# A change to a kernel

A Trainium2 kernel in raw Bass. Each change is traced through the code before it is run; then its result is given, and at the end why.

## The inputs

The reference program's inputs, by name, type and shape:

~~~text
L0_attn_a_x: float32 [4, 512, 256]
L0_attn_a_log_decay: float32 [16]
L0_attn_a_Wq: float32 [256, 256]
L0_attn_a_Wk: float32 [256, 256]
L0_attn_a_Wv: float32 [256, 256]
L0_attn_a_Wo: float32 [256, 256]
L0_attn_a_Wg1: float32 [256, 16]
L0_attn_a_Wg2: float32 [16, 256]
L0_attn_a_norm_w: float32 [256]
L0_attn_b_Wq: float32 [256, 256]
L0_attn_b_Wk: float32 [256, 64]
L0_attn_b_Wv: float32 [256, 64]
L0_attn_b_Wout: float32 [256, 256]
L0_ffn_gate_weight: float32 [32, 256]
L0_ffn_gate_up_proj: float32 [32, 192, 256]
L0_ffn_down_proj: float32 [32, 256, 96]
~~~

## The kernel

This version passes the check below. Parts that the changes do not touch are left out, as marked.

~~~python
from contextlib import ExitStack, contextmanager
import concourse.bass as bass
import numpy as np
from concourse import mybir
F32 = mybir.dt.float32
F32R = mybir.dt.float32r
I32 = mybir.dt.int32
U32 = mybir.dt.uint32
ALU = mybir.AluOpType
ACT = mybir.ActivationFunctionType
AX = mybir.AxisListType
P = 128
B, N, D = 4, 512, 256
TT = N // P
NT = B * TT
KD = D // P
H, HD = 16, 16
KV = 4
G = H // KV
PAD = 32
E, TOPK, KEEP = 32, 8, 0.8
INTER = 96
QKV = D + 2 * KV * HD
ROW = D + 2 * E
# ... lines 25 to 29 left out
STORED = DUMMY + E * P
PARTS_AT = 212960
# ... lines 32 to 37 left out
AREA = 4 * TT * H * HD + TT * QKV + 3 * 4 * TT * KV * HD
# ... lines 39 to 42 left out
    def sem(name):
        given.append(nc.alloc_semaphore(name))
        return given[-1]
# ... lines 46 to 48 left out
class Area:
    def __init__(self, nc, ctx, name, columns):
        ctx.enter_context(nc.sbuf_tensor(name, [P, columns], F32))
        self.nc, self.name, self.end = nc, name, nc.sbuf_base
        self.start = self.end - 4 * columns
class Placer:
    def __init__(self, area, use):
        self.area, self.use, self.at = area, use, area.start
    def take(self, name, shape, dt):
        size = int(np.prod(shape[1:])) * 4
        v = self.area.nc.alloc_sbuf_tensor_at(f"{self.use}_{name}", shape, dt, offset=self.at)
        self.at += (size + 31) // 32 * 32
        assert self.at <= self.area.end
        return v
def loaded_parts(nc, ctx, name, shape):
    hi = ctx.enter_context(nc.sbuf_tensor(f"{name}_hi", shape, F32R))
    area = Area(nc, ctx, f"{name}_area", int(np.prod(shape[1:])))
    return Parts(hi, Placer(area, name).take("lo", shape, F32R)), Placer(area, name).take("raw", shape, F32)
class Steps:
    def __init__(self, eng, sem, base=0):
        self.eng, self.sem, self.base, self.n = eng, sem, base, 0
# ... lines 70 to 74 left out
class Parts:
    def __init__(self, hi, lo):
        self.hi, self.lo = hi, lo
    def __getitem__(self, i):
        return Parts(self.hi[i], self.lo[i])
def product(nc, out, stationary, moving, start, stop):
    pairs = [(s, m, sp, mp) for s, m in zip(stationary, moving) for sp, mp in PASSES]
    for i, (s, m, sp, mp) in enumerate(pairs):
        last = nc.tensor.matmul(out, s.hi if sp == "hi" else s.lo, m.hi if mp == "hi" else m.lo,
# ... lines 84 to 90 stand in the diff
    HT2 = TT // 2
    W = HT2 * P
# ... lines 93 to 99 stand in the diff
            return ctx.enter_context(nc.sbuf_tensor(f"a_{n}", shape, dt))
        def sem(n):
            return signal(f"a_{n}")
        def parts(n, shape):
            return Parts(sb(n + "_hi", shape, F32R), sb(n + "_lo", shape, F32R))
# ... lines 105 to 110 left out
        norm_w = sb("norm_w", [P, D])
        ld_heads = sb("ld_heads", [P, H])
        ld_rows = sb("ld_rows", [P, KD])
        gap = sb("gap", [P, P])
# ... lines 115 to 121 stand in the diff
        k_decay = sb("k_decay", [P, H])
# ... lines 123 to 129 stand in the diff
        v_pad = sb("v_pad", [P, TT, H, PAD])
        g1 = sb("g1", [P, W])
# ... lines 132 to 138 stand in the diff
        o_t = sb("o_t", [P, 2, N])
        og = sb("og", [P, 2, D])
        sq = sb("sq", [P, D])
        ss = sb("ss", [P, H])
# ... lines 143 to 146 left out
        og_t = parts("og_t", [P, KD, P])
        norm = Norm(nc, sb, signal, "a_ln", xn, HT2)
        vec = sem("vec")
        early_loaded, const_loaded, late_loaded = sem("early_loaded"), sem("const_loaded"), sem("late_loaded")
        w_hi_done, w_lo_done = sem("w_hi_done"), sem("w_lo_done")
        k_left_done, decay_raw, decay_done = sem("k_left_done"), sem("decay_raw"), sem("decay_done")
        v_zero, root_set = sem("v_zero"), sem("root_set")
        q_ready, q_sb, k_ready, k_sb = sem("q_ready"), sem("q_sb"), sem("k_ready"), sem("k_sb")
# ... lines 155 to 163 stand in the diff
        scaled, normed = sem("scaled"), sem("normed")
        og_turned, og_hi, og_lo = sem("og_turned"), sem("og_hi"), sem("og_lo")
        y_ready, y_added = sem("y_ready"), sem("y_added")
        bank_front, banks_route, bank_y, bank_turned = 0, [ps[:, 1, :]] * 4, 2, 3
        bank_s, bank_o, bank_kv = 4, 6, 7
        ident_loaded = sem("ident_loaded")
        early = [(w_qkv, w_qkv_raw, d["Wqkv"]), (w_g1, w_g1_raw, d["Wg1"])]
# ... lines 171 to 177 stand in the diff
        def exists(chunk):
            return not isinstance(chunk, int) or 0 <= chunk < NT
        def first(b):
            return isinstance(b, int) and b == 0
        def last(b):
            return isinstance(b, int) and b == B - 1
        def batches(body):
            for b in range(B):
                body(b)
        def steps_at(unit):
            for f in range(B - 1):
                step = unit - (f + 1) * UNITS - FINAL
                if 0 <= step < routing.STEPS:
                    yield step, f
        def scatters_at(unit):
            for f in range(B - 1):
                at = 2 * (unit - (f + 1) * UNITS - FINAL - routing.PLACED)
# ... lines 195 to 197 left out
        def next_half(u, b):
            nth = u // STEPS_AHEAD + 1
            return 2 * b + nth, nth % 2
        def front_of(s, g):
# ... lines 202 to 207 stand in the diff
            return X[:, bass.ds(b * TT + h * HT2, HT2), :]
        def split_loaded(eng, loads, loaded):
            eng.wait_ge(loaded, 16 * len(loads))
            for w, raw, _ in loads:
# ... lines 212 to 218 left out
        def _(sp):
            first_loads(sp, 0)
            sp.dma_start(ident[:, :], d["ident"]).then_inc(ident_loaded, 16)
            for _, raw, src in early:
                sp.dma_start(raw[:, :, :], src.rearrange("p (k n) -> p k n", k=KD)).then_inc(early_loaded, 16)
            for dst, src in consts:
                sp.dma_start(dst[:, :], src).then_inc(const_loaded, 16)
# ... lines 226 to 231 stand in the diff
                x = [xt[:, k, :] for k in range(KD)]
                front, alone = front_of(s, g), isinstance(g, int) and g == 0
                if s == 1:
                    if some(g):
                        pe.wait_ge(kv_sb, HT2 * g)
                    for k in range(KD):
                        norm.turn(pe, g, k, ident, front[:, k * W:(k + 1) * W])
                if s in (2, 3):
# ... lines 240 to 242 left out
                    elif not alone:
                        pe.wait_ge(q_sb, g + 1)
# ... lines 245 to 254 left out
                if s in (5, 7):
                    t = (s - 5) // 2
                    if alone:
                        pe.wait_ge(q_sb if t == 0 else g1_sb, 1)
                    else:
                        pe.wait_ge(g1_sb if t == 0 else gate_sb, g + 1)
                    product(nc, front, [xt[:, k, t * P:(t + 1) * P] for k in range(KD)],
                            [w_qkv[:, k, D:3 * D] for k in range(KD)], True, True).then_inc(kv_ready, 1)
                if s == 6:
# ... lines 264 to 266 left out
                    else:
                        pe.wait_ge(kv_sb, HT2 * g + 1)
                    for t in range(HT2):
                        ins = nc.tensor.matmul(front[:, t * D:(t + 1) * D], g1[:, t * P:(t + 1) * P], w_g2[:, :],
                                               start=True, stop=True)
# ... lines 272 to 287 stand in the diff
                if some((TT - 1) * b + n):
                    pe.wait_ge(outer_masked, (TT - 1) * b + n)
                for m in range(KD):
                    ins = nc.tensor.matmul(ps[:, bank_kv, m * HH * PAD:(m + 1) * HH * PAD],
                                           k_dec[:, n % 2, m * P:(m + 1) * P],
                                           v_pad[:, n, m * HH:(m + 1) * HH, :], start=True, stop=True)
                ins.then_inc(outer_ready, 1)
            def output(i, b):
                n, q = i // QUADS, i % QUADS
                c = TT * b + n
                if q == 0:
                    pe.wait_ge(kv_sb, c + 1)
# ... lines 300 to 305 left out
                    if n >= 1:
                        pe.wait_ge(dec_ready, 2 * (c + 1))
# ... lines 308 to 312 left out
                pe.wait_ge(weight_ready, UNITS * b + i + 1)
# ... lines 314 to 358 left out
            def route(unit):
                for step, f in steps_at(unit):
                    if (step, f) == (0, 0):
                        pe.wait_ge(tables_loaded, 16 * routing.TABLES)
                    routing.tensor(pe, step, f, banks_route)
            pe.wait_ge(ident_loaded, 16)
            for s in range(STEPS_AHEAD):
                if s == 6:
                    pe.wait_ge(const_loaded, 16 * len(consts))
                project(s, 0)
            batches(body)
            output(UNITS - 1, B - 1)
            for u in range(UNITS, UNITS + DRAIN):
                finish(u // QUADS, u % QUADS, B - 1)
                route(UNITS * (B - 1) + u)
        @block.scalar
        def _(act):
            def project(s, g, h):
                front, cols = front_of(s, g), slice(h * W, (h + 1) * W)
                if s == 1:
                    act.wait_ge(norm.turned, KD * (g + 1))
                    nc.scalar.copy(xt.hi[:, :, :],
# ... lines 381 to 388 stand in the diff
                                         ACT.Silu).then_inc(k_sb, 1)
                if s == 4:
                    act.wait_ge(g1_ready, g + 1)
                    nc.scalar.copy(g1[:, :], front[:, 0:W]).then_inc(g1_sb, 1)
                if s in (5, 7):
                    t = (s - 5) // 2
                    act.wait_ge(kv_ready, HT2 * g + t + 1)
                    nc.scalar.activation(k_tok[:, HT2 * h + t, :], front[:, 0:D], ACT.Silu)
                    nc.scalar.activation(v_pad[:, HT2 * h + t, :, 0:HD],
                                         front[:, D:2 * D].rearrange("p (h e) -> p h e", e=HD),
                                         ACT.Silu).then_inc(kv_sb, 1)
                if s == 6:
                    act.wait_ge(gate_ready, g + 1)
                    nc.scalar.activation(gate[:, HT2 * h:HT2 * (h + 1), :],
                                         front.rearrange("p (t n) -> p t n", t=HT2),
                                         ACT.Sigmoid).then_inc(gate_sb, 1)
            def finish(n, q, b):
                c = TT * b + n
                if q == 0 and exists(c - 1):
                    act.wait_ge(o_ready, c)
                    if some(c - 2):
                        act.wait_ge(o_turned, c - 2)
                    nc.scalar.copy(o_t[:, (n - 1) % 2, :], ps[:, bank_o, :]).then_inc(o_sb, 1)
                if q == 3 and exists(c - 2):
                    act.wait_ge(og_turned, c - 1)
                    if some(c - 2):
# ... lines 415 to 434 stand in the diff
                        project(u % STEPS_AHEAD, g, h)
                    route(UNITS * b + u)
            def route(unit):
                for step, f in steps_at(unit):
                    routing.scalar(act, step, f, banks_route)
            split_loaded(act, early, early_loaded)
            for s in range(STEPS_AHEAD):
                project(s, 0, 0)
                if s == 1:
                    act.wait_ge(const_loaded, 16 * len(consts))
                    for h in range(H):
                        ins = nc.scalar.activation(decay[:, h, :], gap[:, :], ACT.Exp, scale=ld_heads[:, h:h + 1])
                    ins.then_inc(decay_raw, 1)
                    for m in range(KD):
                        nc.scalar.activation(q_decay[:, m, :], ahead[:, :], ACT.Exp, scale=ld_rows[:, m:m + 1])
                    act.wait_ge(k_left_done, 1)
                    nc.scalar.activation(k_decay[:, :], k_left[:, :], ACT.Exp)
                    nc.scalar.activation(chunk_decay[:, :], ld_rows[:, :], ACT.Exp,
                                         scale=float(P)).then_inc(decay_raw, 1)
                    act.wait_ge(v_zero, 1)
            split_loaded(act, late, late_loaded)
            batches(body)
            for u in range(UNITS, UNITS + DRAIN):
                finish(u // QUADS, u % QUADS, B - 1)
# ... lines 459 to 475 stand in the diff
                    heads = slice(q * HH, (q + 1) * HH)
                    pool.wait_ge(ms_ready, c - 1)
                    if some(c - 2):
# ... lines 479 to 481 left out
                if q == 2 and exists(c - 1):
                    pool.wait_ge(og_ready, c)
                    if some(c - 1):
                        pool.wait_ge(ss_ready, c - 1)
                    nc.gpsimd.tensor_tensor(sq[:, :], og[:, (n - 1) % 2, :], og[:, (n - 1) % 2, :],
# ... lines 487 to 496 stand in the diff
                    route(UNITS * b + u)
            def route(unit):
                for step, f in steps_at(unit):
                    routing.gpsimd(pool, step, f)
                for f, k in scatters_at(unit):
                    routing.scatter(pool, f, k, xs_dram)
            norm.exponent(pool)
            routing.exponent(pool)
            nc.gpsimd.memset(root[:, :], -0.5).then_inc(root_set, 1)
# ... lines 506 to 513 stand in the diff
                route(UNITS * (B - 1) + u)
        @block.vector
        def _(dve):
            def statistics(g, h, b):
# ... lines 518 to 520 left out
            def project(s, g, h, b):
                if s == 0:
                    norm.scale(dve, g, x_half(g, h, b))
                if s == 1:
                    dve.wait_ge(norm.hi_ready, KD * (g + 1))
                    nc.vector.tensor_tensor(xt.lo[:, :, :], front_of(s, g).rearrange("p (k n) -> p k n", k=KD),
                                            xt.hi[:, :, :].bitcast(F32), ALU.subtract).then_inc(norm.lo_ready, KD)
            def decayed(n, b):
                c = TT * b + n
                dve.wait_ge(kv_sb, c + 1)
                dve.wait_ge(q_sb, 2 * b + n // HT2 + 1)
                if some(c - 1):
                    dve.wait_ge(o_ready, c - 1)
                nc.vector.tensor_tensor(k_dec[:, n % 2, :].rearrange("p (h e) -> p h e", e=HD),
                                        k_tok[:, n, :].rearrange("p (h e) -> p h e", e=HD),
                                        k_decay[:, :, None].broadcast_to([P, H, HD]),
                                        ALU.mult).then_inc(dec_ready, 1)
                nc.vector.tensor_tensor(q_dec[:, n % 2, :, :], q_t[:, :, n * P:(n + 1) * P], q_decay[:, :, :],
                                        ALU.mult).then_inc(dec_ready, 1)
# ... lines 540 to 548 stand in the diff
                    dve.wait_ge(o_ready, TT * b)
                    dve.wait_ge(state_ready, (TT - 2) * b)
                if n >= 1 and some((TT - 2) * b + n - 1):
                    dve.wait_ge(state_ready, (TT - 2) * b + n - 1)
                dst = state[:, 1, :, :] if n == 0 else outer[:, :, :]
                ins = nc.vector.tensor_tensor(dst, ps[:, bank_kv, :].rearrange("p (m c) -> p m c", m=KD),
                                              diagonal[:, None, :].broadcast_to([P, KD, HH * PAD]), ALU.mult)
# ... lines 556 to 566 left out
            def finish(n, q, b):
# ... lines 568 to 576 left out
                if q == 1 and exists(c - 1):
                    dve.wait_ge(o_turned, c)
                    dve.wait_ge(gate_sb, 2 * b + (n - 1) // HT2 + 1)
                    if some(c - 2):
                        dve.wait_ge(normed, c - 2)
                    src = ps[:, bank_turned, :].rearrange("p (h e) -> p h e", e=PAD)[:, :, 0:HD]
                    nc.vector.tensor_tensor(og[:, (n - 1) % 2, :].rearrange("p (h e) -> p h e", e=HD), src,
                                            gate[:, (n - 1) % TT, :].rearrange("p (h e) -> p h e", e=HD),
                                            ALU.mult).then_inc(og_ready, 1)
                if q == 2 and exists(c - 2):
                    rows = og[:, n % 2, :].rearrange("p (h e) -> p h e", e=HD)
                    dve.wait_ge(rrms_ready, 2 * (c - 1))
                    nc.vector.tensor_tensor(rows, rows, rrms[:, :, None].broadcast_to([P, H, HD]),
                                            ALU.mult).then_inc(scaled, 1)
# ... lines 591 to 593 left out
                    nc.vector.tensor_tensor(og_norm[:, :], og[:, n % 2, :], norm_w[:, :], ALU.mult).then_inc(normed, 1)
                if q == 3 and exists(c - 1):
                    dve.wait_ge(sq_ready, c)
                    nc.vector.tensor_reduce(ss[:, :], sq[:, :].rearrange("p (h e) -> p h e", e=HD),
                                            AX.X, ALU.add).then_inc(ss_ready, 1)
# ... lines 599 to 601 left out
                    nc.vector.tensor_scalar(ms[:, :], ss[:, :], 1.0 / HD, 1e-5, ALU.mult, ALU.add).then_inc(ms_ready, 1)
            def route(unit):
                for step, f in steps_at(unit):
                    if step == 0:
                        dve.wait_ge(y_added, TT * (f + 1))
                    if (step, f) == (0, 0):
                        dve.wait_ge(tables_loaded, 16 * routing.TABLES)
                    routing.vector(dve, step, f, banks_route)
            def body(b):
                for u in range(UNITS):
# ... lines 612 to 623 left out
                    if u % STEPS_AHEAD == STEPS_AHEAD - 1 and not last(b):
                        if first(b) and u < STEPS_AHEAD:
                            dve.wait_ge(x_loaded[1], 16)
# ... lines 627 to 631 left out
            dve.wait_ge(x_loaded[0], 16)
# ... lines 633 to 637 left out
            dve.wait_ge(const_loaded, 16 * len(consts))
            nc.vector.tensor_scalar(k_left[:, :], ld_heads[:, :], left[:, 0:1], None,
                                    ALU.mult).then_inc(k_left_done, 1)
            dve.wait_ge(decay_raw, 2)
            nc.vector.tensor_tensor(decay[:, :, :], decay[:, :, :], causal[:, None, :].broadcast_to([P, H, P]),
                                    ALU.mult).then_inc(decay_done, 1)
# ... lines 644 to 649 left out
class Norm:
    def __init__(self, nc, take, signal, name, xn, tiles=TT):
        def sb(n, shape):
            return take(f"{name}_{n}", shape, F32)
        def sem(n):
            return signal(f"{name}_{n}")
        self.nc, self.xn, self.tiles = nc, xn, tiles
# ... lines 657 to 685 left out
    def scale(self, eng, f, x):
# ... lines 687 to 689 left out
        for t in range(self.tiles):
            self.nc.vector.tensor_scalar(self.xn[:, t, :], x[:, t, :], self.mean_var[:, t, 0:1],
                                         self.rstd[:, t:t + 1], ALU.subtract, ALU.mult).then_inc(self.xn_ready, 1)
# ... lines 693 to 698 left out
    def high(self, eng, f, k, xt, bank):
        eng.wait_ge(self.turned, KD * f + k + 1)
        self.nc.scalar.copy(xt.hi[:, k, :], bank[:, 0:self.tiles * P]).then_inc(self.hi_ready, 1)
# ... lines 702 to 723 left out
class Routing:
    STEPS = 15
    PLACED = 13
    RINGS = 2
    ALL = TT * TOPK
    def __init__(self, nc, take, signal, name, X, ident, tables, rows, xt, tab, pads, index):
        def sb(n, shape, dt=F32):
            return take(f"{name}_{n}", shape, dt)
        def sem(n):
            return signal(f"{name}_{n}")
        self.nc, self.X, self.ident, self.tables = nc, X, ident, tables
        self.rows, self.xt, self.tab, self.pads, self.index = rows, xt, tab, pads, index
# ... lines 736 to 764 left out
        self.before = sb("before", [P, TT + 1, E])
# ... lines 766 to 785 left out
        self.row = sb("row", [P, 1])
# ... lines 787 to 794 left out
        self.scattered = [sem(f"scattered{f}") for f in range(B)]
# ... lines 796 to 822 left out
        nc, ps = self.nc, banks
# ... lines 824 to 851 left out
    def scalar(self, act, step, f, banks):
        nc = self.nc
        if step in (4, 5):
            k = step - 4
            act.wait_ge(self.turned, KD * f + k + 1)
            nc.scalar.copy(self.xt[:, k, :], banks[k]).then_inc(self.xt_ready, 1)
# ... lines 858 to 860 left out
    def vector(self, dve, step, f, banks):
# ... lines 862 to 875 left out
        if step == 2:
# ... lines 877 to 879 left out
            rows = self.x_rows(f)
            for t in range(TT):
                nc.vector.tensor_scalar(rows[:, t, 0:D], self.X[:, f * TT + t, :], self.mean_var[:, t, 0:1],
                                        self.rstd[:, t:t + 1], ALU.subtract, ALU.mult).then_inc(self.xn_ready, 1)
# ... lines 884 to 902 left out
        if step == 8:
# ... lines 904 to 907 left out
            src = tables.carry[:, :] if f == 0 else self.before[:, TT, :]
# ... lines 909 to 977 left out
        for n, (after, tiles) in enumerate(PHASES):
# ... lines 979 to 1071 left out
class Results:
    RING = 2
    FOLDS = TOPK.bit_length() - 1
    def __init__(self, nc, sem, X, ys, slots, parts, y_dram):
        self.nc, self.X, self.ys, self.slots, self.parts, self.y_dram = nc, X, ys, slots, parts, y_dram
# ... lines 1077 to 1087 left out
    def scatter(self, pool, u):
        i = self.at(u)
        for j in range(2):
            self.nc.gpsimd.indirect_dma_start(
                self.y_dram, bass.IndirectOffsetOnAxis(self.slots[:, i, j:j + 1].bitcast(U32), 0), self.ys[:, i, j, :],
                None, bounds_check=NT * P * TOPK - 1, oob_is_err=False).then_inc(self.scattered[i], 16)
    def load(self, sp, t):
        if t >= self.RING:
            sp.wait_ge(self.added, t - self.RING + 1)
        rows = self.y_dram[t * P * TOPK:(t + 1) * P * TOPK, :].rearrange("(p r) n -> p r n", r=TOPK)
        sp.dma_start(self.parts[:, t % self.RING, :, :], rows).then_inc(self.loaded[t % self.RING], 16)
    def add(self, dve, t):
        dve.wait_ge(self.loaded[t % self.RING], 16 * (t // self.RING + 1))
        parts, left = self.parts[:, t % self.RING, :, :], TOPK
# ... lines 1102 to 1106 left out
        self.nc.vector.tensor_tensor(self.X[:, t, :], self.X[:, t, :], parts[:, 0, :], ALU.add).then_inc(self.added, 1)
def experts(nc, ident, ps, name, routing, w_gu, w_d, xs_dram, results, steps_at, scatters_at, results_at, loads_at,
            adds_at, out_rows, wait_weights):
    RING = 8
    PAIRS = TILES // 2
    LAST = len(PHASES) - 1
    GU = 2 * INTER
# ... lines 1114 to 1117 left out
    with ExitStack() as ctx:
        signal = ctx.enter_context(signals(nc))
        def sb(n, shape, dt=F32):
            return ctx.enter_context(nc.sbuf_tensor(f"{name}_{n}", shape, dt))
        def sem(n):
            return signal(f"{name}_{n}")
# ... lines 1124 to 1148 left out
        def _(sp):
            def load(i):
# ... lines 1151 to 1163 left out
                sp.dma_start(xs[:, u % RING, j, :], xs_dram[bass.ds(row, P), :]).then_inc(loaded[u % RING], 16)
# ... lines 1165 to 1179 left out
            def store(t):
                sp.wait_ge(results.added, t + 1)
                sp.dma_start(out_rows[:, t, :], results.X[:, t, :]).then_inc(out_stored, 16)
# ... lines 1183 to 1191 left out
            if out_rows is not None:
                for t in range(NT - results.RING, NT):
                    store(t)
                sp.wait_ge(out_stored, 16 * NT)
# ... lines 1196 to 1249 left out
        def _(act):
# ... lines 1251 to 1255 left out
            def silu(u):
# ... lines 1257 to 1259 left out
                src = ps[:, bank_gu[u % 2], 0:2 * GU].rearrange("p (j n) -> p j n", j=2)[:, :, 0:INTER]
                nc.scalar.activation(gate[:, u % 2, :, :], src, ACT.Silu).then_inc(silu_done, 1)
# ... lines 1262 to 1276 left out
        def _(dve):
            def gated(u):
# ... lines 1279 to 1284 left out
                nc.vector.tensor_tensor(h[:, u % 2, :, 0:INTER], up, gate[:, u % 2, :, :],
                                        ALU.mult).then_inc(h_ready, 1)
# ... lines 1287 to 1321 left out
def attention(nc, X, ident, ps, d, area, routing, xs_dram, results, load_down):
    PAIRS = H // 2
    SRC = 4 * HD
    GROUP = TT * 2
    UNITS = KV * GROUP
    ROT = D + KV * HD
    HEADS = H + KV
    LAG = 2
    RING = LAG + 1
    LATE = 6
    with ExitStack() as ctx:
        signal = ctx.enter_context(signals(nc))
        def sb(n, shape, dt=F32):
            return ctx.enter_context(nc.sbuf_tensor(f"b_{n}", shape, dt))
        def sem(n):
            return signal(f"b_{n}")
# ... lines 1338 to 1343 left out
        xt = Parts(sb("xt_hi", [P, KD, N], F32R), sb("xt_lo", [P, KD, N], F32R))
# ... lines 1345 to 1354 left out
        q_t = sb("q_t", [P, PAIRS, N], F32R)
        k_t = sb("k_t", [P, 2 * KV, N], F32R)
# ... lines 1357 to 1367 left out
        vec, const_loaded, zeroed, root_set = sem("vec"), sem("const_loaded"), sem("zeroed"), sem("root_set")
# ... lines 1369 to 1387 left out
        consts = [(w_out_raw[:, :, :].rearrange("p k n -> p (k n)"), d["Wout"]),
# ... lines 1389 to 1398 left out
        def last(b):
            return isinstance(b, int) and b == B - 1
# ... lines 1401 to 1442 left out
        def _(sp):
            sp.dma_start(w_qkv_raw[:, :], d["WqkvB"]).then_inc(w_loaded, 16)
            for dst, src in consts:
                sp.dma_start(dst, src).then_inc(const_loaded, 16)
# ... lines 1447 to 1450 left out
            sp.wait_ge(q_turned, PAIRS * B)
            sp.wait_ge(k_turned, PAIRS * B)
            sp.wait_ge(v_copied, KV * B)
            load_down(sp)
        @block.tensor
        def _(pe):
# ... lines 1457 to 1474 left out
            def turn(f, i):
# ... lines 1476 to 1487 left out
                for t in range(TT):
                    rows = q_stack[:, t * H + 2 * i:t * H + 2 * i + 2, :].rearrange("p r c -> p (r c)")
# ... lines 1490 to 1492 left out
                for t in range(TT):
                    src = k_stack[:, t * KV + g, (1 - low) * SRC:(1 - low) * SRC + P]
# ... lines 1495 to 1534 left out
            def turn_heads(y, b):
                if y == 0:
                    pe.wait_ge(head_ready, KV * (b + 1))
                if last(b):
                    pe.wait_ge(exp_done, UNITS * B)
# ... lines 1540 to 1566 left out
            def body(b, more):
                for u in range(UNITS):
# ... lines 1569 to 1581 left out
                    for step, f in steps_at(u, b):
                        if step == 4:
                            pe.wait_ge(qkv_sb, TT * min(b + 2, B))
# ... lines 1585 to 1597 left out
        def _(act):
# ... lines 1599 to 1619 left out
            def q_out(f, i):
                act.wait_ge(q_turned, PAIRS * f + i + 1)
                nc.scalar.copy(q_t[:, i, :], ps[:, turn_bank(f, i), :]).then_inc(q_parts, 1)
# ... lines 1623 to 1630 left out
            def body(b, more):
                for u in range(UNITS):
# ... lines 1633 to 1646 left out
                    nc.scalar.activation(probs[:, u % RING, :, :], ps[:, 2 * (u % 2):2 * (u % 2) + 2, :], ACT.Exp,
                                         scale=float(HD) ** -0.5).then_inc(exp_done, 1)
# ... lines 1649 to 1652 left out
            act.wait_ge(const_loaded, 16 * len(consts))
# ... lines 1654 to 1662 left out
        def _(pool):
            def prepare(slot, f):
                if slot == 1 and not first(f):
                    norm.invert(pool, f)
                if 11 <= slot < 11 + TT:
                    t = slot - 11
                    pool.wait_ge(qkv_sb, TT * f + t + 1)
                    nc.gpsimd.tensor_tensor(squares[:, t, :], raw[:, t, 0:ROT], raw[:, t, 0:ROT],
                                            ALU.mult).then_inc(squares_done, 1)
# ... lines 1672 to 1700 left out
        def _(dve):
            half = HD // 2
            def rotate(t, f, steps):
                def table(v, o, n):
                    return v[:, t, None, o:o + n].broadcast_to([P, HEADS, n])
                rows, cos_term, sin_term = (v[:, t, 0:ROT].rearrange("p (h e) -> p h e", e=HD)
                                            for v in (raw, term1, term2))
                if first(f) and t == 0:
                    dve.wait_ge(const_loaded, 16 * len(consts))
# ... lines 1710 to 1718 left out
            def prepare(slot, f, done):
# ... lines 1720 to 1744 left out
                if slot == 17:
                    dve.wait_ge(rrms_ready, f + 1)
                    nc.vector.tensor_tensor(raw_q, raw_q, rrms[:, 0, :, None].broadcast_to([P, TT, D]), ALU.mult)
                    nc.vector.tensor_tensor(raw_k, raw_k, rrms[:, 1, :, None].broadcast_to([P, TT, KV * HD]),
                                            ALU.mult).then_inc(rotated, 1)
# ... lines 1750 to 1772 left out
            def k_out(f, i):
                dve.wait_ge(k_turned, PAIRS * f + i + 1)
                nc.vector.tensor_copy(k_t[:, i, :], ps[:, turn_bank(f, i) + 1, :]).then_inc(k_parts, 1)
# ... lines 1776 to 1780 left out
            def normalise(g, b):
# ... lines 1782 to 1787 left out
                nc.vector.tensor_tensor(by_head(heads[:, :, :])[:, :, g * G:(g + 1) * G, :], values[:, :, :, 0:HD],
                                        rsum[:, :, :, None].broadcast_to([P, TT, G, HD]),
                                        ALU.mult).then_inc(head_ready, 1)
# ... lines 1791 to 1849 left out
def program(nc, d, out):
    x_rows = d["x"].rearrange("b (t p) n -> p (b t) n", p=P)
    out_rows = out.rearrange("b (t p) n -> p (b t) n", p=P)
    with ExitStack() as ctx:
        signal = ctx.enter_context(signals(nc))
        def sb(n, shape, dt=F32):
            return ctx.enter_context(nc.sbuf_tensor(n, shape, dt))
        X = sb("X", [P, NT, D])
        ident = sb("ident", [P, P])
        ps = ctx.enter_context(nc.psum_tensor("ps", [P, 8, N], F32))
        w_gu = sb("w_gu", [P, KD, WIDE])
        area = Area(nc, ctx, "area", AREA)
        w_d = {use: Placer(area, use).take("w_d", [P, E * D], F32) for use in ("f", "g")}
        tables = Tables(nc, sb)
        rows = sb("route_rows", [P, Routing.RINGS, TT, ROW])
# ... lines 1865 to 1868 left out
        xs_dram = nc.dram_tensor("expert_rows", (STORED, ROW), F32, kind="Internal").ap()
        y_dram = nc.dram_tensor("result_rows", (NT * P * TOPK, D), F32, kind="Internal").ap()
        slots = sb("result_slots", [P, RESULTS, 2], I32)
        ys = nc.alloc_sbuf_tensor_at("ys", [P, RESULTS, 2, D], F32, offset=RESULTS_AT)
        parts = nc.alloc_sbuf_tensor_at("parts", [P, Results.RING, TOPK, D], F32, offset=PARTS_AT)
        x_loaded = [signal(f"x_loaded{i}") for i in range(2)]
        tables_loaded, pad_loaded = signal("tables_loaded"), signal("pad_loaded")
# ... lines 1876 to 1883 left out
        def load_down(sp, use):
            sp.dma_start(w_d[use][:, :], d["Wdown"]).then_inc(down_loaded[use], 16)
        def first_loads(sp, part):
            if part == 0:
                sp.dma_start(X[:, 0:TT, :], x_rows[:, 0:TT, :]).then_inc(x_loaded[0], 16)
                return
            sp.dma_start(X[:, TT:NT, :], x_rows[:, TT:NT, :]).then_inc(x_loaded[1], 16)
            for dst, src in loads:
# ... lines 1892 to 1898 stand in the diff
        def steps_at(u):
            if u < Routing.STEPS:
                yield u, B - 1
        def scatters_at(u, scattered):
            left = (Routing.ALL - scattered) // 2
            if u < left:
                yield B - 2, scattered + 2 * u
                yield B - 2, scattered + 2 * u + 1
            at = 2 * (u - Routing.PLACED)
            if left <= u and 0 <= at < Routing.ALL:
                yield B - 1, at
# ... lines 1910 to 1932 left out
        for use in ("f", "g"):
            with signals(nc) as of_routing, ExitStack() as held:
                def take(n, shape, dt=F32):
                    return held.enter_context(nc.sbuf_tensor(n, shape, dt))
                routing = Routing(nc, take, of_routing, f"{use}_route", X, ident, tables, rows, route_xt, tab, pads,
# ... lines 1938 to 1944 stand in the diff
                    scattered = 18
                final = use == "g"
                experts(nc, ident, ps, use, routing, w_gu, w_d[use], xs_dram, results, steps_at,
                        lambda u: scatters_at(u, scattered), lambda u: results_at(u, scattered, final),
# ... lines 1949 to 1951 left out
def halves(w):
    return np.ascontiguousarray(w.reshape(KD, P, -1).transpose(1, 0, 2).reshape(P, -1))
def columns(w, n):
    out = np.zeros((w.shape[0], n), w.dtype)
    out[:, :w.shape[1]] = w
    return out
def constants():
# ... lines 1959 to 1967 left out
    c["iota"] = i.astype(f)[:, None].copy()
    c["first_row"] = np.broadcast_to((np.arange(E) * ROOM + 1).astype(f), (P, E)).copy()
    c["carry"] = c["first_row"] * (i == 0).astype(f)[:, None]
    j = np.arange(NT)
    c["whole"] = np.broadcast_to((P * (j + 1)).astype(f), (P, NT)).copy()
    c["part"] = np.broadcast_to((P * j + 1).astype(f), (P, NT)).copy()
    c["dummy"] = (DUMMY + P * np.maximum(i - 2 * E, 0)).astype(f)[:, None].copy()
    c["shift"] = (P * i).astype(f)[:, None] - c["dummy"]
    c["first"] = c["first_row"] - f(1)
    c["expert"] = np.broadcast_to(np.tile(np.arange(E), CLASSES).astype(f), (P, CLASSES * E)).copy()
    c["pad_rows"] = np.zeros((P, ROW), f)
# ... lines 1979 to 1986 stand in the diff
    for name, v in (("sin", np.concatenate([-sin, sin], 1)), ("cos", np.concatenate([cos, cos], 1))):
        c[name] = v.reshape(TT, P, HD).transpose(1, 0, 2).reshape(P, -1).astype(f)
    return {k: np.ascontiguousarray(v) for k, v in c.items()}
def layout(v):
    a = {"x": v["L0_attn_a_x"]}
    p = "L0_attn_a_"
    a["Wqkv"] = halves(np.concatenate([v[p + "Wq"], v[p + "Wk"], v[p + "Wv"]], 1))
# ... lines 1994 to 1996 left out
    a["norm_w"] = np.broadcast_to(v[p + "norm_w"], (P, D))
# ... lines 1998 to 2018 left out
~~~

## The check

Each version is built for the chip and then run in the instruction-level simulator with its race detector on. The run must end, and the outputs must be finite and agree with the reference within bounds. A version can fail by a data race, a semaphore race, a deadlock, NaN or inf, wrong values, a read of memory that it has not written, or a refusal by the build. The simulator fills memory that was never written with NaN and refuses most reads of bytes that still belong to an earlier tile.

## Change 1, to the kernel above

~~~diff
--- before.py
+++ after.py
@@ -84,7 +84,7 @@
                                 start=start and i == 0, stop=stop and i == len(pairs) - 1,
                                 skip_group_check=True)
     return last
-def lightning(nc, X, ident, ps, d, routing, xs_dram, tables_loaded, first_loads, x_loaded):
+def lightning(nc, X, ident, ps, d, area, routing, xs_dram, tables_loaded, first_loads, load_down, x_loaded):
     HH = H // KD
     QUADS = H // 4
     UNITS = QUADS * TT
@@ -93,7 +93,6 @@
     STEPS_AHEAD = UNITS // 2
     DRAIN = 11
     FINAL = 2 * QUADS + 2
-    BY_ACT = 40
     with ExitStack() as ctx:
         signal = ctx.enter_context(signals(nc))
         def sb(n, shape, dt=F32):
@@ -115,7 +114,7 @@
         causal = sb("causal", [P, P])
         ahead = sb("ahead", [P, P])
         left = sb("left", [P, 1])
-        head_rows = sb("head_rows", [P, HH])
+        parity = sb("parity", [P, 2])
         diagonal = sb("diagonal", [P, HH * PAD])
         decay = sb("decay", [P, H, P])
         q_decay = sb("q_decay", [P, KD, P])
@@ -123,7 +122,8 @@
         k_left = sb("k_left", [P, H])
         chunk_decay = sb("chunk_decay", [P, KD])
         xn = sb("xn", [P, HT2, D])
-        xt = parts("xt", [P, KD, W])
+        early_only = Placer(area, "a")
+        xt = Parts(early_only.take("xt_hi", [P, KD, W], F32R), early_only.take("xt_lo", [P, KD, W], F32R))
         q_t = sb("q_t", [P, KD, N])
         k_t = sb("k_t", [P, KD, N])
         k_tok = sb("k_tok", [P, TT, D])
@@ -132,7 +132,7 @@
         gate = sb("gate", [P, TT, D])
         k_dec = sb("k_dec", [P, 2, D])
         q_dec = sb("q_dec", [P, 2, KD, P])
-        q_mask = sb("q_mask", [P, 2, 4, P])
+        q_par = sb("q_par", [P, KD, 2, N])
         weights = sb("weights", [P, 2, 4, P])
         state = sb("state", [P, 2, KD, HH * PAD])
         outer = sb("outer", [P, KD, HH * PAD])
@@ -155,9 +155,8 @@
         kv_ready, kv_sb = sem("kv_ready"), sem("kv_sb")
         g1_ready, g1_sb = sem("g1_ready"), sem("g1_sb")
         gate_ready, gate_sb = sem("gate_ready"), sem("gate_sb")
-        dec_ready, mask_ready = sem("dec_ready"), sem("mask_ready")
+        dec_ready = sem("dec_ready")
         score_ready, weight_ready = sem("score_ready"), sem("weight_ready")
-        mask_copied = sem("mask_copied")
         outer_ready, outer_masked, state_ready = sem("outer_ready"), sem("outer_masked"), sem("state_ready")
         o_ready, o_sb, o_turned, og_ready = sem("o_ready"), sem("o_sb"), sem("o_turned"), sem("og_ready")
         sq_ready, ss_ready, ms_ready, rrms_ready = sem("sq_ready"), sem("ss_ready"), sem("ms_ready"), sem("rrms_ready")
@@ -171,7 +170,7 @@
         late = [(w_o, w_o_raw, d["Wo"])]
         consts = [(w_g2, d["Wg2"]), (norm_w, d["norm_w"]), (ld_heads, d["ld_heads"]), (ld_rows, d["ld_rows"]),
                   (gap, d["gap"]), (causal, d["causal"]), (ahead, d["ahead"]), (left, d["left"]),
-                  (head_rows, d["head_rows"]), (diagonal, d["diagonal"])]
+                  (parity, d["parity"]), (diagonal, d["diagonal"])]
         block = ctx.enter_context(nc.Block())
         def some(count):
             return not isinstance(count, int) or count > 0
@@ -202,6 +201,8 @@
             if isinstance(g, int) and g == 0:
                 return ps[:, (bank_front, bank_y, bank_turned)[(s - 1) % 3], :]
             return ps[:, bank_front, :]
+        def scores_of(q, r):
+            return ps[:, bank_s + r, q % 2 * 2 * P:(q % 2 + 1) * 2 * P]
         def is_next(u, b):
             return not (last(b) and u >= STEPS_AHEAD)
         def x_half(g, h, b):
@@ -226,6 +227,8 @@
             for _, raw, src in late:
                 sp.dma_start(raw[:, :, :], src.rearrange("p (k n) -> p k n", k=KD)).then_inc(late_loaded, 16)
             first_loads(sp, 1)
+            sp.wait_ge(kv_sb, NT)
+            load_down(sp)
         @block.tensor
         def _(pe):
             def project(s, g):
@@ -272,16 +275,16 @@
                     ins.then_inc(gate_ready, 1)
             def scores(i, b):
                 n, q = i // QUADS, i % QUADS
-                if UNITS * b + i < BY_ACT:
-                    pe.wait_ge(mask_ready, UNITS * b + i + 1)
-                else:
-                    pe.wait_ge(mask_copied, UNITS * b + i - BY_ACT + 1)
                 if q == 0 and n % HT2 == 0:
+                    pe.wait_ge(q_sb, 2 * b + n // HT2 + 1)
                     pe.wait_ge(k_sb, 2 * b + n // HT2 + 1)
                 if some(UNITS * b + i - 1):
                     pe.wait_ge(weight_ready, UNITS * b + i - 1)
-                nc.tensor.matmul(ps[:, bank_s + q % 2, :], k_t[:, q // 2, n * P:(n + 1) * P],
-                                 q_mask[:, q % 2, :, :], start=True, stop=True).then_inc(score_ready, 1)
+                for r in range(2):
+                    rows = slice(P // 2 * (q % 2) + P // 4 * r, P // 2 * (q % 2) + P // 4 * (r + 1))
+                    ins = nc.tensor.matmul(scores_of(q, r), k_t[rows, q // 2, n * P:(n + 1) * P],
+                                           q_par[rows, q // 2, :, n * P:(n + 1) * P], start=True, stop=True)
+                ins.then_inc(score_ready, 1)
             def outer_product(n, b):
                 pe.wait_ge(dec_ready, 2 * (TT * b + n) + 1)
                 pe.wait_ge(kv_sb, TT * b + n + 1)
@@ -381,8 +384,11 @@
                                    front.rearrange("p (k n) -> p k n", k=KD)).then_inc(norm.hi_ready, KD)
                 if s == 2:
                     act.wait_ge(q_ready, g + 1)
-                    nc.scalar.activation(q_t[:, :, cols], front.rearrange("p (m n) -> p m n", m=KD),
-                                         ACT.Silu).then_inc(q_sb, 1)
+                    src = front.rearrange("p (m n) -> p m n", m=KD)
+                    nc.scalar.activation(q_t[:, :, cols], src, ACT.Silu)
+                    for j in range(2):
+                        ins = nc.scalar.activation(q_par[:, :, j, cols], src, ACT.Silu, scale=parity[:, j:j + 1])
+                    ins.then_inc(q_sb, 1)
                 if s == 3:
                     act.wait_ge(k_ready, g + 1)
                     nc.scalar.activation(k_t[:, :, cols], front.rearrange("p (m n) -> p m n", m=KD),
@@ -415,20 +421,8 @@
                         act.wait_ge(y_ready, c - 2)
                     nc.scalar.copy(og_t.hi[:, :, :],
                                    ps[:, bank_y, 0:D].rearrange("p (k n) -> p k n", k=KD)).then_inc(og_hi, 1)
-            def mask(unit):
-                if BY_ACT <= unit < B * UNITS:
-                    u = unit % UNITS
-                    n, q = u // QUADS, u % QUADS
-                    if q == 0 and n % HT2 == 0:
-                        act.wait_ge(q_sb, 2 * (unit // UNITS) + n // HT2 + 1)
-                    act.wait_ge(score_ready, unit - 1)
-                    for j in range(4):
-                        ins = nc.scalar.activation(q_mask[:, q % 2, j, :], q_t[:, q // 2, n * P:(n + 1) * P], ACT.Copy,
-                                                   scale=head_rows[:, (q % 2) * 4 + j:(q % 2) * 4 + j + 1])
-                    ins.then_inc(mask_copied, 1)
             def body(b):
                 for u in range(UNITS):
-                    mask(UNITS * b + u + 1)
                     finish(u // QUADS, u % QUADS, b)
                     if is_next(u, b):
                         g, h = next_half(u, b)
@@ -459,17 +453,6 @@
                 route(UNITS * (B - 1) + u)
         @block.gpsimd
         def _(pool):
-            def mask(u, b):
-                if UNITS * b + u >= BY_ACT:
-                    return
-                n, q = u // QUADS, u % QUADS
-                if q == 0 and n % HT2 == 0:
-                    pool.wait_ge(q_sb, 2 * b + n // HT2 + 1)
-                if some(UNITS * b + u - 1):
-                    pool.wait_ge(score_ready, UNITS * b + u - 1)
-                src = q_t[:, q // 2, n * P:(n + 1) * P][:, None, :].broadcast_to([P, 4, P])
-                rows = head_rows[:, (q % 2) * 4:(q % 2) * 4 + 4][:, :, None].broadcast_to([P, 4, P])
-                nc.gpsimd.tensor_tensor(q_mask[:, q % 2, :, :], src, rows, ALU.mult).then_inc(mask_ready, 1)
             def finish(n, q, b):
                 c = TT * b + n
                 if q in (0, 1) and exists(c - 2):
@@ -487,10 +470,6 @@
                                             ALU.mult).then_inc(sq_ready, 1)
             def body(b):
                 for u in range(UNITS):
-                    if u + 1 < UNITS:
-                        mask(u + 1, b)
-                    elif not last(b):
-                        mask(0, b + 1)
                     finish(u // QUADS, u % QUADS, b)
                     if u % STEPS_AHEAD == STEPS_AHEAD - 1 and not last(b):
                         norm.invert(pool, 2 * b + u // STEPS_AHEAD + 2)
@@ -506,8 +485,6 @@
             pool.wait_ge(root_set, 1)
             norm.invert(pool, 0)
             norm.invert(pool, 1)
-            pool.wait_ge(const_loaded, 16 * len(consts))
-            mask(0, 0)
             batches(body)
             for u in range(UNITS, UNITS + DRAIN):
                 finish(u // QUADS, u % QUADS, B - 1)
@@ -540,9 +517,10 @@
             def weigh(u, b):
                 q = u % QUADS
                 dve.wait_ge(score_ready, UNITS * b + u + 1)
-                nc.vector.tensor_tensor(weights[:, q % 2, :, :],
-                                        ps[:, bank_s + q % 2, :].rearrange("p (j c) -> p j c", j=4),
-                                        decay[:, 4 * q:4 * q + 4, :], ALU.mult).then_inc(weight_ready, 1)
+                nc.vector.tensor_tensor(weights[:, q % 2, :, :].rearrange("p (r j) c -> p r (j c)", r=2),
+                                        ps[:, bank_s:bank_s + 2, q % 2 * 2 * P:(q % 2 + 1) * 2 * P],
+                                        decay[:, 4 * q:4 * q + 4, :].rearrange("p (r j) c -> p r (j c)", r=2),
+                                        ALU.mult).then_inc(weight_ready, 1)
             def own_blocks(n, b):
                 dve.wait_ge(outer_ready, (TT - 1) * b + n + 1)
                 if n == 0 and not first(b):
@@ -1892,7 +1870,6 @@
                 sp.dma_start(dst, src).then_inc(tables_loaded, 16)
             sp.dma_start(tables.pad_rows[:, :], d["pad_rows"]).then_inc(pad_loaded, 16)
             sp.dma_start(w_gu[:, :, :], d["Wgu"].rearrange("p (k n) -> p k n", k=KD)).then_inc(gu_loaded, 16)
-            load_down(sp, "f")
             sp.wait_ge(pad_loaded, 16)
             sp.dma_start(xs_dram[DUMMY:STORED, :].rearrange("(b p) n -> p b n", p=P),
                          tables.pad_rows[:, None, :].broadcast_to([P, E, ROW])).then_inc(dummy_stored, 16)
@@ -1938,7 +1915,8 @@
                                   index)
                 results = Results(nc, lambda n: signal(f"{use}_result_{n}"), X, ys, slots, parts, y_dram)
                 if use == "f":
-                    lightning(nc, X, ident, ps, d, routing, xs_dram, tables_loaded, first_loads, x_loaded)
+                    lightning(nc, X, ident, ps, d, area, routing, xs_dram, tables_loaded, first_loads,
+                              lambda sp: load_down(sp, "f"), x_loaded)
                     scattered = 8
                 else:
                     attention(nc, X, ident, ps, d, area, routing, xs_dram, held_results, lambda sp: load_down(sp, "g"))
@@ -1979,8 +1957,8 @@
     c["pad_rows"][:, D + E:] = NOWHERE
     t = np.arange(TT)
     c["slot"] = (TOPK * (t[None, :] * P + i[:, None]) - TOPK * t[None, :] - 1).astype(f)
-    c["head_rows"] = (i[:, None] // HD == np.arange(P // HD)[None, :]).astype(f)
-    c["diagonal"] = np.repeat(c["head_rows"], PAD, axis=1)
+    c["parity"] = (i[:, None] // HD % 2 == np.arange(2)[None, :]).astype(f)
+    c["diagonal"] = np.repeat((i[:, None] // HD == np.arange(P // HD)[None, :]).astype(f), PAD, axis=1)
     scale = f(10000.0) ** (np.arange(0, HD, 2, dtype=f) / f(HD))
     angle = np.arange(N, dtype=f)[:, None] * (f(1.0) / scale)[None, :]
     sin, cos = np.sin(angle), np.cos(angle)
~~~

### Trace

1. Hunks in order.
- `lightning(...)` gains `area` and `load_down`; `BY_ACT` goes.
- `head_rows` [P, 8] becomes `parity` [P, 2].
- `xt` moves from its own SBUF to the start of `area`.
- `q_mask` [P,2,4,P] becomes `q_par` [P,KD,2,N].
- `mask_ready` and `mask_copied` go; `consts` keeps ten entries.
- `scores_of(q, r)` is new: bank 4+r, 256 columns chosen by `q % 2`.
- SP gains `sp.wait_ge(kv_sb, NT)` and `load_down(sp)`; `first_loads` loses its `load_down`.
- `scores` issues two 32-row matmuls.
- ACT step 2 issues three Silus before `q_sb`.
- The ACT and Pool masks go, with Pool's `const_loaded` wait.
- `weigh` reads banks 4 and 5 together.
- The host constants `parity` and `diagonal` are rebuilt.

2. Space. Here KD=2, W=256, N=512. Removed: `q_mask` 2·4·128·4 = 4096 B, and the two `xt` parts 2·(2·256·4) = 4096 B. Added: `q_par` 2·2·512·4 = 8192 B. `head_rows` was 32 B and `parity` is 8 B. Net growth is not positive. `area` has 4096+1536+3072 = 8704 columns, so both 2048 B `xt` parts fit. Closed.

3. Can `w_d` land in `area` while `xt` is live? `load_down` follows `sp.wait_ge(kv_sb, NT)`, with NT=16. ACT raises `kv_sb` once at s=5 and once at s=7 in each half, and there are 8 halves, so 16 is reached at s=7 of the last half. That Silu follows `act.wait_ge(kv_ready, HT2 * g + t + 1)`, which is 16 for g=7, t=1. `kv_ready` is raised by the last matmul of `product(...)`, the last reader of `xt`. Step 6 reads `g1`. The Trainium skill's TensorE page states that matmuls start and end in program order, so earlier readers are finished too. The ACT and DVE writes of `xt` precede those reads. The wait closes it.

4. Does that SP wait hang? In the printed SP order it follows `first_loads(sp, 1)`, so every input load of the block, the dummy store included, is already issued. Nothing printed in this block needs `down_loaded`. No cycle.

5. First use of `parity`. Its DMA belongs to `consts`. ACT's prologue executes `act.wait_ge(const_loaded, 16 * len(consts))` after `project(1,0,0)`, and the Silus with `scale=parity[:, j:j + 1]` are in s=2. The scale is a legal [P,1] operand. A masked row gives Silu(0·x)=0; an unmasked one gives Silu(x). Both columns of `q_par` are written for `cols` before `q_sb` rises. The first Silu's `q_t` is covered because ScalarE is strict FIFO and the increment sits on the third Silu. Written before read.

6. Values. For q=3, r=1, rows are 64+32=96 to 127 of block m=1. These hold heads 8+6 and 8+7, that is 14 and 15. `parity` column j keeps head 14+j. `decay[:, 12:16]` split `(r j)` puts head 12+2r+j at (r, j), which agrees. For q=0, r=0, rows 0:32 hold heads 0 and 1, again agreeing. Both matmul operands start at the same partition, one of 0, 32, 64, 96, which are legal row tiles. Each output is 256 fp32 columns within one bank. `weigh` has one PSUM and one SBUF input, each seen as [P,2,256]. `diagonal` has the same values as before.

7. Reuse of `q_par`. At u=2 ACT writes half 1 of batch b; at u=10 it writes half 0 of batch b+1. Each write waits `act.wait_ge(q_ready, g + 1)`, raised on TensorE by a projection. The last scores on the old half 1 are units 8–15 of batch b−1, and on the old half 0 are units 0–7 of batch b. PE's body lines are left out, but with one scores unit per body unit those precede the projections at u=2 and u=10, and matmuls end in order. DVE's `decayed` still waits for `q_sb` before reading `q_t`. Closed under that order.

8. Removed waits. The two mask semaphores have no printed waiter left. `scores` now waits `q_sb` and `k_sb` itself at n=0 and n=2, where a new half begins. Pool's printed remaining work uses `og`, `sq` and `root`, not a constant. Lines 479–481 are not shown; nothing printed depends on the lost wait.

9. Banks of the scores. Before, `ps[:, bank_s + q % 2, :]` gave even units bank 4 and odd units bank 5. Now unit 0 writes banks 4 and 5, columns 0–255, and unit 1 writes banks 4 and 5, columns 256–511. The bytes are disjoint while the banks are shared.

10. What separates `scores(1)` from `weigh(0)`? For i=1, b=0, `some(0)` is false, so no weight wait is made. `score_ready` 1 starts `weigh(0)` on DVE, reading banks 4 and 5. For i=2 the wait is `weight_ready >= 1`, which covers `weigh(0)` and not `weigh(1)`. For i=63 it is 62, which covers units 0–61 while `weigh(62)` may be reading. The wait protects the same column half two units back, not the other half of the same bank.

11. Could another PE wait supply the missing edge? `output(i, b)` has `pe.wait_ge(weight_ready, UNITS * b + i + 1)`. If the body issued `output(u-1)` before `scores(u)`, that would order `weigh(u-1)` first. The body's lines 314–358 are left out. The trailing `output(UNITS - 1, B - 1)` shows that output runs a unit late. `weights` has two slots by `q % 2`, and `weigh(u)` waits only `score_ready`; this suits `scores(u)` followed by `output(u-1)`, where `score_ready` u+1 proves `output(u-2)` complete. With output first, one slot would do. The evidence favours scores first, though it is not shown outright.

12. Under that order, after `scores(u)` PE runs `output(u-1)`, some projection or routing, then `scores(u+1)`. `weigh(u)` covers 512 fp32 elements with a PSUM operand at 1×, over half a microsecond. Nothing makes PE wait for it. The skill's PSUM page says a TensorE write and a VectorE read in one bank × quadrant collide even on disjoint columns, and that the bank must be guarded, not the address. All four quadrants are written and read here.

13. Row tiles. Within a unit, r=0 and r=1 go to banks 4 and 5, so concurrent row tiles do not share a bank. Unit 1's row tile 64 shares bank 4 with unit 0's tile 0, with other PE work likely between. This is a weaker hazard than step 12.

14. Weighing. The SBUF aliasing, head mapping and new operands close. What remains open is `scores(i)` writing banks 4 and 5 while `weigh(i-1)` reads them, with only `weight_ready >= i-1` between. The forecast is a PSUM bank conflict between TensorE and VectorE, early in the first batch. The doubt is the hidden PE body order, or a check that goes only by bytes; in either case the version would pass.

Verdict before the run: it fails with a data race (chance of passing: 39 in 100).

### Result

The version failed with a data race.

~~~text
PsumBankConflict: PSUM bank conflict (core 0): PE WRITE(ps) and the earlier PE WRITE(ps) both use PSUM bank 4, partitions 0-31, and nothing orders them: the earlier instruction is PE instruction #49 and engine PE is only synchronized with PE instructions through #34. PSUM collision: two Tensor Engine matmuls from different row tiles (stationary operands at SBUF partitions 0 and 64, tiling mode 32x128) write the same PSUM bank quadrant (partitions 0-127 and 0-127) without ordering. The PE array runs different row tiles of one tiling mode concurrently; on trn2 this is NRT error 1004 (PSUM_COLLISION) at 4 or more fp32 columns per matmul and silently wrong sums at 1-2 columns.
Prior Instruction I-161 :  PE Matmult wait:S[a_k_sb]>=1 out=[dt.float32@ps_set+2048:[[4096, 128], [1, 256]]] in=[dt.float32@a_q_par_set:[[2048, 32], [512, 2], [1, 128]], dt.float32@a_k_t_set:[[1024, 32], [1, 128]]] start_tensor_calc=True stop_tensor_calc=True tile_size=(32, 128) tile_position=(0, 0) 
Current Instruction I-163 :  PE Matmult out=[dt.float32@ps_set+2304:[[4096, 128], [1, 256]]] in=[dt.float32@a_q_par_set+131072:[[2048, 32], [512, 2], [1, 128]], dt.float32@a_k_t_set+65536:[[1024, 32], [1, 128]]] start_tensor_calc=True stop_tensor_calc=True tile_size=(32, 128) tile_position=(64, 0) 
~~~

## Trying a fix

Step 13 found this pair: I-161 is unit 0's row tile 0, I-163 unit 1's row tile 64, both on bank 4. Bank 5 has the same slip with tiles 32 and 96. Waiting for the immediately preceding `weigh` orders these writes and also closes step 12's read conflict.

~~~diff
--- before.py
+++ after.py
@@ -279,6 +279,6 @@
                     pe.wait_ge(q_sb, 2 * b + n // HT2 + 1)
                     pe.wait_ge(k_sb, 2 * b + n // HT2 + 1)
-                if some(UNITS * b + i - 1):
-                    pe.wait_ge(weight_ready, UNITS * b + i - 1)
+                if some(UNITS * b + i):
+                    pe.wait_ge(weight_ready, UNITS * b + i)
                 for r in range(2):
                     rows = slice(P // 2 * (q % 2) + P // 4 * r, P // 2 * (q % 2) + P // 4 * (r + 1))
~~~

For unit 1 the wait becomes `weight_ready` 1. That increment follows `weigh(0)`, which waited for `score_ready` 1, so both matmuls and the read of unit 0 are over. Every later unit follows likewise, across batches. The main risk is a cycle through the left-out PE and DVE bodies; with scores first in each unit none appears. A fault hidden behind this one, in the moved `xt` or `q_par`, remains possible. Chance of passing: 80 in 100.

The patched version passed the check.

The pass confirms that the wait on `weigh(i-1)` removes the reported conflict, and that no cycle or second fault stops the checked run; the patched version was not run on a chip. It does not prove the forecast's "scores first", which is a condition on left-out lines. The patch cures the fault and gives up the overlap of `scores(i)` with `weigh(i-1)`. The row tiles and `q_par` stay, and the mask work on ACT and Pool stays removed. No other printed place needs mending.

## Why change 1 failed

The deciding rule stands in the message and on the Trainium skill's PSUM page: two row tiles of one tiling mode may not write one bank × quadrant at the same time, and queue order does not keep them apart. A wait or an explicit drain must.

In the first kernel each score matmul used all 128 rows and alternate units used alternate banks.

A chip would be harmed: that page measures error 1004 at four or more fp32 columns, and here there are 256.

The trace in hindsight. The forecast of failure was right, but mainly by another cause: step 14 blamed "a PSUM bank conflict between TensorE and VectorE", while the message names two PE writes. Step 13 held the true pair and put it aside. False there: "with other PE work likely between" (the two instructions have only one id between them) and "a weaker hazard" (it is the fault reported). Steps 9 and 10 decided: shared banks, and no weight wait for i=1.

Steps 7 and 11 rested on the left-out PE body order, and step 12 built on step 11. The closeness of the two ids supports scores before output at the start. Step 12's write against `weigh(i-1)` was not reported; by the printed waits `scores` itself leaves it open, and the patched version's wait on `weight_ready` closes it.

To carry over. When a full-height matmul is split into row tiles, list every pair of different row tiles of one tiling mode that write one PSUM bank in the same 32-partition quadrant, across consecutive units too, and look for a wait or an explicit drain between them; disjoint columns and queue order do not separate them.
